# Rebalancing depthwise taps between engines, and an earlier scale and transpose-back for the first attention half

A Trainium2 kernel in raw Bass, reviewed for correctness before it was run.

## The reference

~~~python
import numpy as np
import jax
import jax.numpy as jnp
def _softmax(x, axis=-1):
    return jax.nn.softmax(x, axis=axis)
def _gelu(x):
    return jax.nn.gelu(x, approximate=True)
def _silu(x):
    return jax.nn.silu(x)
def _sigmoid(x):
    return jax.nn.sigmoid(x)
def _layernorm(x, axis=-1, eps=1e-05):
    m = jnp.mean(x, axis=axis, keepdims=True)
    v = jnp.var(x, axis=axis, keepdims=True)
    return (x - m) / jnp.sqrt(v + eps)
def _scatter_add(tgt, idx, src, axis=0):
    return tgt.at[idx].add(src)
def _segment_sum(src, seg, n):
    return jax.ops.segment_sum(src, seg, n)
kernel_name = 'mk_metaformer_d1_conv_nchw512_r2_c18b30'
def setup_inputs(seed: int=0):
    np.random.seed(seed)
    _w = jnp.asarray
    def _rec_inputs():
        import jax
        import jax.numpy as jnp
        _gk = jax.random.key(seed)
        x = -0.0003929 + 0.9999 * jax.random.normal(jax.random.fold_in(_gk, 1), (8, 256, 32, 32), jnp.float32)
        return x
    x = _rec_inputs()
    def _L0_conv_setup():
        import jax, jax.numpy as jnp
        import numpy as np
        DIM = 8
        EPS_ATT = 1e-15
        BN_EPS = 1e-05
        def conv2d(x, w, groups=1, padding=0):
            return jax.lax.conv_general_dilated(x, w, window_strides=(1, 1), padding=[(padding, padding), (padding, padding)], dimension_numbers=('NCHW', 'OIHW', 'NCHW'), feature_group_count=groups)
        key = jax.random.key(seed)
        ks = jax.random.split(key, 8)
        B, C, H, W = (8, 256, 32, 32)
        TD = 256
        s = lambda k, shape, fan: jax.random.normal(k, shape, jnp.float32) * (1.0 / np.sqrt(fan))
        return {'x': jax.random.normal(ks[0], (B, C, H, W), jnp.float32), 'qkv_w': s(ks[1], (3 * TD, C, 1, 1), C), 'agg_dw_w': s(ks[2], (3 * TD, 1, 5, 5), 25), 'agg_pw_w': s(ks[3], (3 * TD, 3 * TD // (3 * 32), 1, 1), 8), 'proj_w': s(ks[4], (C, 2 * TD, 1, 1), 2 * TD), 'bn_gamma': jnp.ones((C,), jnp.float32), 'bn_beta': jnp.zeros((C,), jnp.float32), 'bn_mean': jax.random.normal(ks[5], (C,), jnp.float32) * 0.1, 'bn_var': jax.random.uniform(ks[6], (C,), jnp.float32, 0.5, 1.5)}
    _L0_conv_all = _L0_conv_setup()
    _L0_conv_in = {k: v for k, v in _L0_conv_all.items() if k in ('qkv_w', 'agg_dw_w', 'agg_pw_w', 'proj_w', 'bn_gamma', 'bn_beta', 'bn_mean', 'bn_var')}
    del _L0_conv_all
    def _L0_ffn_setup():
        import jax, jax.numpy as jnp
        import numpy as np
        N_CONST = 6
        PARTITIONS_OF_6 = [(6,), (5, 1), (4, 2), (4, 1, 1), (3, 3), (3, 2, 1), (3, 1, 1, 1), (2, 2, 2), (2, 2, 1, 1), (2, 1, 1, 1, 1), (1, 1, 1, 1, 1, 1)]
        N_EXPERTS = 6
        TOP_K = 2
        def _partition_weights():
            w = np.zeros((len(PARTITIONS_OF_6), N_EXPERTS), dtype=np.float32)
            for i, partition in enumerate(PARTITIONS_OF_6):
                for j, part in enumerate(partition):
                    if j < N_EXPERTS:
                        w[i, j] = part / N_CONST
            return jnp.asarray(w)
        key = jax.random.key(seed)
        ks = jax.random.split(key, 6)
        B, S, D, F, E, P = (32, 1024, 256, 341, 6, 11)
        scale_in = 1.0 / np.sqrt(D)
        scale_hid = 1.0 / np.sqrt(F)
        return {'x': jax.random.normal(ks[0], (B, S, D), dtype=jnp.float32), 'router_w': jax.random.normal(ks[1], (P, D), dtype=jnp.float32) * scale_in, 'W1': jax.random.normal(ks[2], (E, D, F), dtype=jnp.float32) * scale_in, 'b1': jax.random.normal(ks[3], (E, F), dtype=jnp.float32) * 0.01, 'W2': jax.random.normal(ks[4], (E, F, D), dtype=jnp.float32) * scale_hid, 'b2': jax.random.normal(ks[5], (E, D), dtype=jnp.float32) * 0.01}
    _L0_ffn_all = _L0_ffn_setup()
    _L0_ffn_in = {k: v for k, v in _L0_ffn_all.items() if k in ('router_w', 'W1', 'b1', 'W2', 'b2')}
    del _L0_ffn_all
    return {'x': x, 'L0_conv_qkv_w': _L0_conv_in['qkv_w'], 'L0_conv_agg_dw_w': _L0_conv_in['agg_dw_w'], 'L0_conv_agg_pw_w': _L0_conv_in['agg_pw_w'], 'L0_conv_proj_w': _L0_conv_in['proj_w'], 'L0_conv_bn_gamma': _L0_conv_in['bn_gamma'], 'L0_conv_bn_beta': _L0_conv_in['bn_beta'], 'L0_conv_bn_mean': _L0_conv_in['bn_mean'], 'L0_conv_bn_var': _L0_conv_in['bn_var'], 'L0_ffn_router_w': _L0_ffn_in['router_w'], 'L0_ffn_W1': _L0_ffn_in['W1'], 'L0_ffn_b1': _L0_ffn_in['b1'], 'L0_ffn_W2': _L0_ffn_in['W2'], 'L0_ffn_b2': _L0_ffn_in['b2']}
def reference(x, L0_conv_qkv_w, L0_conv_agg_dw_w, L0_conv_agg_pw_w, L0_conv_proj_w, L0_conv_bn_gamma, L0_conv_bn_beta, L0_conv_bn_mean, L0_conv_bn_var, L0_ffn_router_w, L0_ffn_W1, L0_ffn_b1, L0_ffn_W2, L0_ffn_b2):
    import jax
    import jax.numpy as jnp
    def _L0_conv_ref(x, qkv_w, agg_dw_w, agg_pw_w, proj_w, bn_gamma, bn_beta, bn_mean, bn_var):
        import jax, jax.numpy as jnp
        import numpy as np
        DIM = 8
        EPS_ATT = 1e-15
        BN_EPS = 1e-05
        def conv2d(x, w, groups=1, padding=0):
            return jax.lax.conv_general_dilated(x, w, window_strides=(1, 1), padding=[(padding, padding), (padding, padding)], dimension_numbers=('NCHW', 'OIHW', 'NCHW'), feature_group_count=groups)
        B, _, H, W = x.shape
        qkv = conv2d(x, qkv_w)
        dw_groups = agg_dw_w.shape[0]
        pw_groups = qkv.shape[1] // agg_pw_w.shape[1]
        agg = conv2d(qkv, agg_dw_w, groups=dw_groups, padding=2)
        agg = conv2d(agg, agg_pw_w, groups=pw_groups)
        ms = jnp.concatenate([qkv, agg], axis=1)
        n_h = ms.shape[1] // (3 * DIM)
        t = ms.reshape(B, n_h, 3 * DIM, H * W).transpose(0, 1, 3, 2)
        q = jax.nn.relu(t[..., :DIM])
        k = jax.nn.relu(t[..., DIM:2 * DIM])
        v = t[..., 2 * DIM:]
        v = jnp.concatenate([v, jnp.ones(v.shape[:-1] + (1,), v.dtype)], axis=-1)
        kv = jnp.einsum('bhnd,bhne->bhde', k, v)
        out = jnp.einsum('bhnd,bhde->bhne', q, kv)
        out = out[..., :-1] / (out[..., -1:] + EPS_ATT)
        out = out.transpose(0, 1, 3, 2).reshape(B, n_h * DIM, H, W)
        out = conv2d(out, proj_w)
        inv = jax.lax.rsqrt(bn_var + BN_EPS) * bn_gamma
        out = out * inv[:, None, None] + (bn_beta - bn_mean * inv)[:, None, None]
        return out
    def _L0_ffn_ref(x, router_w, W1, b1, W2, b2):
        import jax, jax.numpy as jnp
        import numpy as np
        N_CONST = 6
        PARTITIONS_OF_6 = [(6,), (5, 1), (4, 2), (4, 1, 1), (3, 3), (3, 2, 1), (3, 1, 1, 1), (2, 2, 2), (2, 2, 1, 1), (2, 1, 1, 1, 1), (1, 1, 1, 1, 1, 1)]
        N_EXPERTS = 6
        TOP_K = 2
        def _partition_weights():
            w = np.zeros((len(PARTITIONS_OF_6), N_EXPERTS), dtype=np.float32)
            for i, partition in enumerate(PARTITIONS_OF_6):
                for j, part in enumerate(partition):
                    if j < N_EXPERTS:
                        w[i, j] = part / N_CONST
            return jnp.asarray(w)
        pw = _partition_weights()
        token_repr = x.mean(axis=1)
        logits = token_repr @ router_w.T
        probs = jax.nn.softmax(logits, axis=-1)
        topk_vals, topk_idx = jax.lax.top_k(probs, TOP_K)
        topk_vals = topk_vals / topk_vals.sum(axis=-1, keepdims=True)
        expert_weights = jnp.einsum('bk,bke->be', topk_vals, pw[topk_idx])
        expert_weights = jnp.where(expert_weights > 1e-06, expert_weights, 0.0)
        h = jax.nn.gelu(jnp.einsum('bsd,edf->ebsf', x, W1) + b1[:, None, None, :], approximate=False)
        out_e = jnp.einsum('ebsf,efd->ebsd', h, W2) + b2[:, None, None, :]
        return jnp.einsum('be,ebsd->bsd', expert_weights, out_e)
    def _gn(v, G=32, eps=1e-05):
        B_, C_, H_, W_ = v.shape
        g = v.reshape(B_, G, C_ // G, H_, W_)
        m = jnp.mean(g, axis=(2, 3, 4), keepdims=True)
        s = jnp.var(g, axis=(2, 3, 4), keepdims=True)
        return ((g - m) / jnp.sqrt(s + eps)).reshape(v.shape)
    def _ln_c(v, eps=1e-06):
        m = jnp.mean(v, axis=1, keepdims=True)
        s = jnp.var(v, axis=1, keepdims=True)
        return (v - m) / jnp.sqrt(s + eps)
    def _ln_t(v, eps=1e-05):
        m = jnp.mean(v, axis=-1, keepdims=True)
        s = jnp.var(v, axis=-1, keepdims=True)
        return (v - m) / jnp.sqrt(s + eps)
    def _to_tokens(v):
        B_, C_, H_, W_ = v.shape
        return v.reshape(B_, C_, H_ * W_).transpose(0, 2, 1)
    def _from_tokens(t, like):
        B_, C_, H_, W_ = like.shape
        return t.transpose(0, 2, 1).reshape(B_, C_, H_, W_)
    x = x + _L0_conv_ref(_ln_c(x), L0_conv_qkv_w, L0_conv_agg_dw_w, L0_conv_agg_pw_w, L0_conv_proj_w, L0_conv_bn_gamma, L0_conv_bn_beta, L0_conv_bn_mean, L0_conv_bn_var)
    t = _to_tokens(x)
    t = t + _L0_ffn_ref(_ln_t(t), L0_ffn_router_w, L0_ffn_W1, L0_ffn_b1, L0_ffn_W2, L0_ffn_b2)
    x = _from_tokens(t, x)
    return x
_drawn_inputs = setup_inputs
def setup_inputs(seed=0):
    import zlib
    import numpy as np
    out = dict(_drawn_inputs(seed))
    spreads = {'L0_conv_bn_gamma': (1.0, 0.6), 'L0_conv_bn_beta': (0.0, 0.1)}
    factors = {'L0_conv_bn_var': 17.264, 'L0_ffn_b1': 8.0, 'L0_ffn_b2': 8.0, 'L0_conv_agg_pw_w': 2.971}
    for name, (base, spread) in spreads.items():
        noise = np.random.default_rng([zlib.crc32(name.encode()), seed]).standard_normal(out[name].shape)
        drawn = base * np.exp(spread * noise) if base else spread * noise
        out[name] = jnp.asarray(drawn.astype(out[name].dtype))
    for name, factor in factors.items():
        out[name] = (out[name] * factor).astype(out[name].dtype)
    return out
~~~

## The kernel before

This version passed the check below.

Parts that the change does not touch are left out, as marked.

~~~python
import numpy as np
from contextlib import ExitStack
import concourse.bass as bass
from concourse import mybir
F32 = mybir.dt.float32
F16 = mybir.dt.float16
U32 = mybir.dt.uint32
ALU = mybir.AluOpType
ACT = mybir.ActivationFunctionType
AX_X = mybir.AxisListType.X
P = 128
B, C, HH, WW = 8, 256, 32, 32
T = HH * WW
CT = C // P
QKV = 3 * C
QT = QKV // P
DIM = 8
TAPS = 5
E, F = 6, 341
FT = (E * F + P - 1) // P
NP_ = 11
CH = 512
NCH = T // CH
TT = T // P
HG = P // DIM
RD = P + HG
WB = 2
GB = 4
LAG = 3
X_SCALE, W_SCALE, G_SCALE = 256.0, 64.0, 16.0
EARLY = 0
LN_C_EPS, LN_T_EPS, ATT_EPS, BN_EPS = 1e-6, 1e-5, 1e-15, 1e-5
CENTER = (TAPS // 2) * TAPS + TAPS // 2
LAST_TAP = CENTER + 1
BASE_TAPS = [CENTER + TAPS, CENTER - TAPS, CENTER - 1, CENTER + 2 * TAPS, CENTER - 2 * TAPS, CENTER - 2,
             CENTER + TAPS + 1, CENTER - TAPS - 1]
def base_taps(first, m):
    return (0 if m < 2 else len(BASE_TAPS)) if first else 3
def tap_order(first, pair):
    skip = BASE_TAPS[:base_taps(first, 2 * pair)] + [CENTER, LAST_TAP]
    return [CENTER] + [t for t in range(TAPS * TAPS) if t not in skip] + [LAST_TAP, None]
def tap_ops(first, pair):
    return sum(2 * len(tap_order(first, p)) for p in range(pair))
def schedule(a, d, c, f):
    o = []
    first_f = EARLY if f and not d and c else 0
    last_f = EARLY if f and d and not a else 0
    features = [(0, n) for n in range(first_f, NCH * FT)] if f else []
    features += [(1, n) for n in range(last_f)]
    todo = list(features)
    def second(k):
        e, n = features[k]
        o.append(("second", n, e))
        if n % FT == FT - 1:
            o.append(("final", n // FT))
    def ffn(k):
        for _ in range(k):
            if todo and (todo[0][0] == 0 or o.count(("exp",))):
                k = len(features) - len(todo)
                e, n = todo.pop(0)
                o.append(("ffn", n, e))
                if k > 0:
                    o.append(("gsplit", features[k - 1][1], features[k - 1][0]))
                if k >= LAG:
                    second(k - LAG)
    def with_base(items):
        for item in items:
            o.append(item)
            o.extend(waiting[:at_a_time])
            del waiting[:at_a_time]
    def qkv(m):
        with_base(("qkv", m, ch) for ch in range(NCH))
    def agg(*ms):
        o.extend(("agg", m, ch) for m in ms for ch in range(NCH))
    first = d and not c
    waiting = [("base", 1, m, i) for m in range(2, QT) for i in range(base_taps(first, m))] if d else []
    at_a_time = 6 if first else 1
    def spread_out(items, every):
        for n, item in enumerate(items):
            o.append(item)
            if n % every == every - 1:
                ffn(1)
    if d:
        qkv(4)
        qkv(5)
    ffn(1)
    if a:
        o.extend([("squares", 0), ("sums", 0)])
    if a and not d:
        o.append(("weights", 0))
    if c:
        agg(4, 5)
        at_a_time = 2
        with_base([("kv", 1, 0), ("kv", 1, 1)])
        at_a_time = 1
        o.append(("mask", 1))
    if a:
        o.append(("stats", 0, 0))
    ffn(1)
    if a:
        o.extend([("stats", 0, 1), ("rnorm", 0)])
    if c:
        spread_out([("att", 1, t) for t in range(TT)], 1)
        o.append(("scale", 1))
    ffn(1)
    if a:
        o.extend([("rbc", 0, ch) for ch in range(NCH)] + [("apply", 0)])
    if a and not d:
        o.append(("weights", 1))
    ffn(1)
    if c:
        o.extend(("back", 1, ch, g) for ch in range(NCH) for g in range(2))
    if a:
        o.extend([("high", 0), ("low", 0)])
    if c:
        with_base(("proj", ch, m) for ch in range(NCH) for m in range(CT))
    if d:
        o.append(("relu_q",))
        spread_out([("tok", t) for t in range(2)], 1)
    if c:
        o.extend([("squares", 1), ("sums", 1)])
    if d:
        spread_out([("tok", t) for t in range(2, TT)], 1)
        with_base([("kv", 0, 0), ("kv", 0, 1)])
        o.append(("mask", 0))
    if c:
        o.extend([("stats", 1, 0), ("rnorm", 1)])
    ffn(1)
    if d:
        spread_out([("att", 0, t) for t in range(TT)], 1)
    if c:
        o.extend([("rbc", 1, ch) for ch in range(NCH)] + [("apply", 1)])
    ffn(2)
    if c:
        o.extend([("high", 1), ("low", 1)])
    ffn(1)
    if c:
        o.append(("usum",))
    if a:
        qkv(0)
        qkv(1)
    if c:
        o.append(("logits",))
    ffn(1)
    o.extend(waiting)
    if d:
        o.append(("scale", 0))
        agg(0, 1)
        o.extend(("back", 0, ch, g) for ch in range(NCH) for g in range(2))
    waiting = [("base", 0, m, i) for m in range(2) for i in range(base_taps(not d, m))] if a else []
    ffn(2)
    if a:
        qkv(2)
    if d:
        with_base(("agg", m, ch) for m in (2, 3) for ch in range(NCH))
    o.extend(waiting)
    if c and not a:
        o.append(("exp",))
    ffn(len(todo))
    if f:
        o.append(("gsplit", features[-1][1], features[-1][0]))
        second(len(features) - LAG)
    for ch in range(NCH):
        if a:
            o.append(("qkv", 3, ch))
        if f:
            second(len(features) - LAG + 1 + ch)
    if c and a:
        o.append(("exp",))
    return o
BANKED = ("qkv", "agg", "kv", "stats", "rbc", "att", "back", "proj", "tok", "logits", "ffn")
def fills(order):
    return {it: n for n, it in enumerate([it for it in order if it[0] in BANKED])}
def past(s, k):
    return not isinstance(s, int) or s >= k
def build(nc, x, w_qkv, w_dw, w_pw, w_proj, bn, bn_rows, w_router, w1, b1, w2, b2, parts, out):
    with ExitStack() as ctx:
        def sb(name, shape, dt=F32):
            return ctx.enter_context(nc.sbuf_tensor(name, shape, dt))
        def sem(name):
            return ctx.enter_context(nc.semaphore(name))
        wqh, wql = (sb(n, [P, CT, QKV], F16) for n in ("wqh", "wql"))
        w1h, w1l = (sb(n, [P, CT, FT * P], F16) for n in ("w1h", "w1l"))
        w2h, w2l = (sb(n, [P, FT, C], F16) for n in ("w2h", "w2l"))
        wp = sb("wp", [P, 2 * CT, C])
        pw = sb("pw", [P, QT, P])
        dww = sb("dww", [P, QT, TAPS * TAPS])
        b1s = sb("b1s", [P, FT])
        b2s = sb("b2s", [P, CT, E])
        rws = sb("rws", [P, CT, NP_])
        pws = sb("pws", [P, FT + E, NP_])
        bnc = sb("bnc", [P, 4, CT])
        ident = sb("ident", [P, P])
        blk = sb("blk", [P, P])
        hm = sb("hm", [P, HG])
        mean_w = sb("mean_w", [P, P])
        spread = sb("spread", [P, P])
        iota11 = sb("iota11", [P, NP_])
        pbias = sb("pbias", [P, CT])
        xa = sb("xa", [P, CT, T])
        nrm = sb("nrm", [P, CT, T])
        xh, xl = (sb(n, [P, CT, T], F16) for n in ("xh", "xl"))
        yrs = [sb(f"yr{i}", [P, CT, T]) for i in range(2)]
        ths, tls = ([sb(f"{n}{i}", [P, CT, T], F16) for i in range(2)] for n in ("th", "tl"))
        rb = sb("rb", [P, T])
        qkvs = sb("qkvs", [P, QT, T])
        dwo = sb("dwo", [P, QT, T])
        qr = sb("qr", [P, 2, T])
        kt = sb("kt", [P, TT, 2, P])
        vt = sb("vt", [P, TT, 2, P + 2])
        ac = sb("ac", [P, 2, T])
        kvr = sb("kvr", [P, 2, P + 1])
        kvm = sb("kvm", [P, 2, RD])
        tapb = sb("tapb", [P, 2, T])
        den = sb("den", [P, TT, 2, HG])
        sum_b = sb("sum_b", [P, 2, CH])
        hb = sb("hb", [P, GB, CH])
        gh, gl = (sb(n, [P, GB, CH], F16) for n in ("gh", "gl"))
        st = [sb(f"st{i}", [P, 2, TT]) for i in range(2)]
        sv = [sb(f"sv{i}", [P, 4, TT]) for i in range(2)]
        mhalf = sb("mhalf", [P, TT])
        us = sb("us", [P, CT])
        lg = sb("lg", [P, 16])
        mx = sb("mx", [P, 8])
# ... lines 225 to 238 left out
        dacc = ctx.enter_context(nc.psum_tensor("dacc", [P, 2, T], F32))
        acc = ctx.enter_context(nc.psum_tensor("acc", [P, CT, CH], F32))
        wbk = [ctx.enter_context(nc.psum_tensor(f"wbk{i}", [P, CH], F32)) for i in range(WB)]
# ... lines 242 to 281 left out
        exp_made = sem("exp_made")
        route = sem("route")
        g_high = sem("g_high")
        g_scaled = sem("g_scaled")
# ... lines 286 to 292 left out
        SEED = 4
        NB = CT * NCH
        ROUTE = 13
        block = ctx.enter_context(nc.Block())
        KINDS = [(1, 0, 0, 0), (1, 1, 0, 0), (1, 1, 1, 0), (1, 1, 1, 1), (0, 1, 1, 1), (0, 0, 1, 1), (0, 0, 0, 1)]
        FULL = KINDS[3]
        ORD = {k: schedule(*k) for k in KINDS}
        FIL = {k: fills(o) for k, o in ORD.items()}
        NF = {k: len(f) for k, f in FIL.items()}
        assert all(n % WB == 0 for n in NF.values()) and B % 2 == 0
        def tail(kind, s, it):
            before = FULL if kind == FULL and past(s, 4) else KINDS[KINDS.index(kind) - 1]
            return NF[before] - (FIL[before][it] + 1)
        def is_first(j):
            return isinstance(j, int) and j == 0
        def taps_done(j, pair):
            if is_first(j):
                return tap_ops(True, pair)
            return j * tap_ops(False, QT // 2) + (tap_ops(True, QT // 2) - tap_ops(False, QT // 2)
                                                  + tap_ops(False, pair))
        def base_done(j, m):
            def before(first, m):
                return sum(base_taps(first, i) for i in range(m))
            if is_first(j):
                return before(True, m)
            return j * before(False, QT) + (before(True, QT) - before(False, QT) + before(False, m))
        def drained_qkv(kind, s, base, d, m):
            if d == 1 and m < 4:
                return base - tail(kind, s, ("qkv", m, NCH - 1))
            return base + (FIL[kind]["qkv", m, NCH - 1] + 1)
        def clip(tap):
            dy, dx = tap // TAPS - TAPS // 2, tap % TAPS - TAPS // 2
            oy, iy, ny = max(0, -dy), max(0, dy), HH - abs(dy)
            ox, ix, nx = max(0, -dx), max(0, dx), WW - abs(dx)
            return (slice(oy, oy + ny), slice(ox, ox + nx)), (slice(iy, iy + ny), slice(ix, ix + nx))
        def final_first(kind):
            o = ORD[kind]
            return kind[3] and o.index(("final", 0)) < o.index(("proj", 0, 0))
        def run_steps(eng, step, peeled=4):
            base = 0
# ... lines 333 to 340 left out
            for s in range(peeled + 2 * pairs, B + 3):
                kind = KINDS[max(3, 4 + s - B)]
                step(kind, s, s % 2, base)
                base += NF[kind]
        @block.sync
        def _(sp):
# ... lines 347 to 366 left out
            def step(kind, s, par, base):
# ... lines 368 to 371 left out
                if kind[3]:
                    jf = s - 3
                    yr = yrs[1 - par]
                    for c in range(NCH):
                        sp.wait_ge(out_made, jf * NB + (SEED + (c + 1) * CT))
                        sp.dma_start(out[bass.ds(jf, 1), :, c * CH:(c + 1) * CH].rearrange("o (k p) n -> p (o k) n", p=P),
                                     yr[:, :, c * CH:(c + 1) * CH]).then_inc(out_stored, 16)
                    if not isinstance(s, int) or s <= B:
                        sp.wait_ge(out_stored, jf * (16 * NCH) + 16 * NCH)
                        sp.dma_start(yr[:], x[bass.ds(s - 1, 1)].rearrange("o (k p) n -> p (o k) n", p=P)
                                     ).then_inc(yr_loaded, 16)
            run_steps(sp, step, peeled=3)
            sp.wait_ge(out_stored, B * NCH * 16)
        @block.tensor
        def _(pe):
# ... lines 387 to 403 left out
            def step(kind, s, par, base):
# ... lines 405 to 409 left out
                for it in ORD[kind]:
# ... lines 411 to 440 left out
                    elif what == "tok":
                        t = it[1]
                        if t == 0:
                            pe.wait_ge(bank_drained, base + (FIL[kind]["qkv", 5, NCH - 1] + 1))
                        for i in range(4):
                            last = nc.tensor.transpose(b[:, i * P:(i + 1) * P], qkvs[:, 2 + i, t * P:(t + 1) * P],
                                                       ident[:])
                    elif what == "kv":
                        h, g = it[1:]
                        if g == 0:
                            src = ("agg", 5, NCH - 1) if h else ("tok", TT - 1)
                            pe.wait_ge(bank_drained, base + (FIL[kind][src] + 1))
                        for t in range(TT):
                            last = nc.tensor.matmul(b[:, 0:P + 1], kt[:, t, g, :], vt[:, t, g, 0:P + 1],
                                                    start=(t == 0), stop=(t == TT - 1))
                    elif what == "att":
# ... lines 457 to 461 left out
                        for g in range(2):
                            last = nc.tensor.matmul(b[:, g * RD:(g + 1) * RD], qr[:, g, t * P:(t + 1) * P],
                                                    kvm[:, g, :], start=True, stop=True)
                    elif what == "back":
                        h, c, g = it[1:]
                        if g == 0:
# ... lines 468 to 471 left out
                    elif what == "proj":
                        c, m = it[1:]
                        if c == 0 and m == 0:
                            pe.wait_ge(bank_drained, base + (FIL[kind]["back", 1, NCH - 1, 1] + 1))
                        for k in range(2 * CT):
                            last = nc.tensor.matmul(b[:], wp[:, k, m * P:(m + 1) * P],
# ... lines 478 to 507 left out
            def split_product(dst, wh, wl, dh, dl, m, c):
                parts = [(w, d, k) for w, d in ((wh, dh), (wh, dl), (wl, dh)) for k in range(CT)]
                for i, (w, d, k) in enumerate(parts):
                    last = nc.tensor.matmul(dst, w[:, k, m * P:(m + 1) * P], d[:, k, c * CH:(c + 1) * CH],
                                            start=(i == 0), stop=(i == len(parts) - 1))
                return last
            def second(kind, jf, base, f):
                c, t = f // FT, f % FT
                pe.wait_ge(g_low, jf * (NCH * FT) + (f + 1))
                if t == 0:
                    pe.wait_ge(acc_drained, jf * NB + (SEED + c * CT))
# ... lines 519 to 527 left out
        def _(act):
            act.wait_ge(consts_made, 1)
            act.sem_inc(acc_drained, SEED)
            def step(kind, s, par, base):
# ... lines 532 to 537 left out
                for it in ORD[kind]:
                    what = it[0]
                    if what == "weights":
                        if it[1] == 0:
                            act.wait_ge(q_centred, 4)
                            nc.scalar.activation(wqh[:], wqr, ACT.Copy, scale=W_SCALE).then_inc(q_high, 1)
                            act.wait_ge(setup_dve, 2)
                            nc.scalar.activation(bnr[:, 1, :], bnr[:, 1, :], ACT.Sqrt).then_inc(bn_root, 1)
                            nc.scalar.activation(bnc[:, 3, :], bnc[:, 3, :], ACT.Sqrt).then_inc(bn_root, 1)
                        else:
                            act.wait_ge(w1_centred, 4)
                            nc.scalar.activation(w1h[:], w1r, ACT.Copy, scale=W_SCALE).then_inc(w_high, 1)
                            act.wait_ge(w2_loaded, 32)
                            for i in range(2):
                                nc.scalar.activation(w2h[:, i * (FT // 2):(i + 1) * (FT // 2)], w2r[i], ACT.Copy,
                                                     scale=W_SCALE).then_inc(w_high, 1)
                        continue
                    if what == "base":
# ... lines 556 to 558 left out
                        x3 = qkvs[:, m, :].rearrange("p (y x) -> p y x", x=WW)
                        w = dww[:, m, BASE_TAPS[i]:BASE_TAPS[i] + 1]
                        if i == 0:
                            act.wait_ge(bank_drained, drained_qkv(kind, s, base, d, m))
                            (oy, ox), (iy, ix) = clip(BASE_TAPS[0])
                            d3 = dwo[:, m, :].rearrange("p (y x) -> p y x", x=WW)
                            ins = nc.scalar.activation(d3[:, oy, :], x3[:, iy, :], ACT.Copy, scale=w)
                        else:
                            if not (is_first(jj) and done == 0 and i == 1):
                                act.wait_ge(tap_added, done + (i - 1))
                            ins = nc.scalar.activation(tapb[:, i % 2, :], qkvs[:, m, :], ACT.Copy, scale=w)
                        ins.then_inc(tap_scaled, 1)
                        continue
                    if what == "high":
                        L = it[1]
# ... lines 574 to 578 left out
                    if what == "gsplit":
                        f, e = it[1:]
                        if f == 0:
                            act.wait_ge(route, (jf + e) * ROUTE + ROUTE)
                        act.wait_ge(bank_drained, base + (FIL[kind]["ffn", f, e] + 1))
                        w = ewg[1 - par if e == 0 else par][:, f % FT:f % FT + 1]
                        nc.scalar.activation(gh[:, f % GB, :], hb[:, f % GB, :], ACT.Copy, scale=w).then_inc(g_high, 1)
                        continue
                    if what == "squares":
                        L = it[1]
# ... lines 589 to 601 left out
                    if what == "usum":
                        for m in range(CT):
                            act.wait_ge(normed[1], j * 2 + 2)
                            if m:
                                act.wait_ge(u_made, j * 2 + m)
                            nc.scalar.activation(rb[:, :], nrm[:, m, :], ACT.Copy, scale=1.0 / (T * X_SCALE),
                                                 accum_out=us[:, m:m + 1]).then_inc(u_made, 1)
                        continue
# ... lines 610 to 615 left out
                    if what == "final":
                        c = it[1]
                        act.wait_ge(summed_up, jf * NCH + (c + 1))
                        for m in range(CT):
                            if c == 0 and kind[2] and not final_first(kind):
                                act.wait_ge(y_made, j * NB + NB)
                            act.wait_ge(out_made, jf * NB + (SEED + c * CT + m - 1))
                            nc.scalar.activation(sum_b[:, m, :], acc[:, m, :], ACT.Identity,
                                                 scale=1.0 / (W_SCALE * G_SCALE),
                                                 bias=obs[1 - par][:, m:m + 1]).then_inc(acc_drained, 1)
                        continue
# ... lines 627 to 631 left out
                    if what == "qkv":
# ... lines 633 to 640 left out
                        last = nc.scalar.activation(qkvs[:, m, c * CH:(c + 1) * CH], b[:], ACT.Copy,
                                                    scale=1.0 / (X_SCALE * W_SCALE))
                    elif what == "agg":
                        m, c = it[1:]
# ... lines 645 to 659 left out
                    elif what == "att":
# ... lines 661 to 663 left out
                        last = nc.scalar.activation(den[:, t, :, :], bt[:, :, P:RD], ACT.Copy, bias=ATT_EPS)
                    elif what == "back":
                        h, c, g = it[1:]
                        last = nc.scalar.activation((ac, qr)[h][:, g, c * CH:(c + 1) * CH], b[:], ACT.Copy)
# ... lines 668 to 685 left out
                    elif what == "ffn":
                        f = it[1]
                        last = nc.scalar.activation(hb[:, f % GB, :], b[:], ACT.Gelu, bias=b1s[:, f % FT:f % FT + 1],
                                                    scale=1.0 / (X_SCALE * W_SCALE))
                    last.then_inc(bank_drained, 1)
            run_steps(act, step)
        @block.gpsimd
        def _(pool):
# ... lines 694 to 743 left out
            def norm_apply(L, src, kind, base):
                pool.wait_ge(bank_drained, base + (FIL[kind]["rbc", L, NCH - 1] + 1))
                for m in range(CT):
                    nc.gpsimd.tensor_tensor(nrm[:, m, :], src[:, m, :], rb[:, :], ALU.mult).then_inc(normed[L], 1)
# ... lines 748 to 754 left out
            def scale_att(h, jj):
                for c in range(NCH):
                    pool.wait_ge(rden_made[h], jj * 2 + (c + 1))
                    tl = slice(c * (CH // P), (c + 1) * (CH // P))
# ... lines 759 to 766 left out
            def step(kind, s, par, base):
                j = s - 2
                jf = s - 3
                for it in ORD[kind]:
# ... lines 771 to 773 left out
                    elif what == "base":
# ... lines 775 to 781 left out
                        else:
                            pool.wait_ge(tap_added, done + i)
                            (oy, ox), (iy, ix) = clip(BASE_TAPS[i])
                            t3 = tapb[:, i % 2, :].rearrange("p (y x) -> p y x", x=WW)
                            ins = nc.gpsimd.tensor_tensor(d3[:, oy, ox], d3[:, oy, ox], t3[:, iy, ix], ALU.add)
                        ins.then_inc(tap_added, 1)
                    elif what == "low":
                        L = it[1]
# ... lines 790 to 792 left out
                    elif what == "apply":
                        L = it[1]
                        norm_apply(L, (xa, yrs[par])[L], kind, base)
                    elif what == "mask":
                        mask_kv(it[1], kind, base)
                    elif what == "scale":
                        scale_att(it[1], s - 1 - it[1])
                    elif what == "proj":
# ... lines 801 to 812 left out
                    elif what == "gsplit":
                        f, e = it[1:]
                        pool.wait_ge(g_high, (jf + e) * (NCH * FT) + (f + 1))
                        pool.sem_inc(pool_gate, 1)
                        nc.gpsimd.tensor_scalar(hb[:, f % GB, :], hb[:, f % GB, :], ewg[1 - par if e == 0 else par][:, f % FT:f % FT + 1],
                                                0.0, ALU.mult, ALU.add).then_inc(g_scaled, 1)
                        pool.wait_ge(g_scaled, (jf + e) * (NCH * FT) + (f + 1))
                        nc.gpsimd.tensor_tensor(gl[:, f % GB, :], hb[:, f % GB, :], gh[:, f % GB, :], ALU.subtract
                                                ).then_inc(g_low, 1)
            run_steps(pool, step)
        @block.vector
        def _(dve):
# ... lines 825 to 841 left out
            dve.wait_ge(bn_root, 2)
            nc.vector.reciprocal(bnr[:, 1, :], bnr[:, 1, :]).then_inc(setup_dve, 1)
            nc.vector.reciprocal(bnc[:, 3, :], bnc[:, 3, :]).then_inc(setup_dve, 1)
            dve.wait_ge(setup_dve, 4)
            nc.vector.tensor_tensor(bnr[:, 0, :], bnr[:, 0, :], bnr[:, 1, :], ALU.mult).then_inc(setup_dve, 1)
            nc.vector.tensor_tensor(bnc[:, 0, :], bnc[:, 0, :], bnc[:, 3, :], ALU.mult).then_inc(setup_dve, 1)
            dve.wait_ge(setup_dve, 6)
            nc.vector.tensor_tensor(bnc[:, 2, :], bnc[:, 2, :], bnc[:, 0, :], ALU.mult).then_inc(setup_dve, 1)
            nc.vector.tensor_tensor(wp[:], wp[:], bnr[:, 0, :].unsqueeze(1).to_broadcast([P, 2 * CT, C]), ALU.mult
                                    ).then_inc(setup_dve, 1)
            dve.wait_ge(setup_dve, 7)
            nc.vector.tensor_tensor(pbias[:], bnc[:, 1, :], bnc[:, 2, :], ALU.subtract).then_inc(setup_dve, 1)
            dve.wait_ge(w_high, 1)
            nc.vector.scalar_tensor_tensor(out=w1l[:], in0=w1r, scalar=W_SCALE, in1=w1h[:],
                                           op0=ALU.mult, op1=ALU.subtract).then_inc(setup_dve, 1)
            dve.wait_ge(w_high, 3)
            for i in range(2):
                tl = slice(i * (FT // 2), (i + 1) * (FT // 2))
                nc.vector.scalar_tensor_tensor(out=w2l[:, tl], in0=w2r[i], scalar=W_SCALE, in1=w2h[:, tl],
                                               op0=ALU.mult, op1=ALU.subtract).then_inc(setup_dve, 1)
            dve.wait_ge(consts_made, 1)
            dve.wait_ge(w_loaded, 16 * (4 + HG))
            nc.vector.tensor_tensor(pw[:], pw[:], blk[:].unsqueeze(1).to_broadcast([P, QT, P]), ALU.mult
                                    ).then_inc(setup_dve, 1)
            dve.wait_ge(setup_dve, 13)
            nc.vector.memset(rt[:], 0.0).then_inc(weights_ready, 1)
            def rden_task(h, c, j, par, kind, base):
                dve.wait_ge(bank_drained, base + (FIL[kind]["att", h, (c + 1) * (CH // P) - 1] + 1))
                tl = slice(c * (CH // P), (c + 1) * (CH // P))
                nc.vector.reciprocal(den[:, tl], den[:, tl]).then_inc(rden_made[h], 1)
            def max_task(j, drained):
                dve.wait_ge(bank_drained, drained)
                dve.sem_inc(dve_gate, 1)
                nc.vector.max(mx[:], lg[:]).then_inc(route, 1)
                dve.wait_ge(route, j * ROUTE + 1)
                dve.sem_inc(dve_gate, 1)
                nc.vector.max_index(ix[:], mx[:], lg[:]).then_inc(route, 1)
                nc.vector.tensor_scalar(rt[:, 0:1], mx[:, 0:1], -1.0, None, ALU.mult).then_inc(max_made, 1)
            def route_task(j):
                dve.wait_ge(exp_made, j * 2 + 2)
                nc.vector.reciprocal(rt[:, 4:5], rt[:, 1:2]).then_inc(route, 1)
                dve.wait_ge(route, j * ROUTE + 3)
                nc.vector.tensor_scalar(rt[:, 6:8], rt[:, 2:4], rt[:, 4:5], None, ALU.mult, ALU.add,
                                        accum_out=rt[:, 8:9]).then_inc(route, 1)
                nc.vector.tensor_copy(rt[:, 12:14], ix[:, 0:2]).then_inc(route, 1)
                dve.wait_ge(route, j * ROUTE + 5)
                nc.vector.reciprocal(rt[:, 9:10], rt[:, 8:9]).then_inc(route, 1)
                dve.wait_ge(route, j * ROUTE + 6)
                nc.vector.tensor_scalar(rt[:, 10:12], rt[:, 6:8], rt[:, 9:10], None, ALU.mult).then_inc(route, 1)
                dve.wait_ge(route, j * ROUTE + 7)
                for i in range(2):
                    ins = nc.vector.tensor_scalar(wsel[:, i, :], iota11[:], rt[:, 12 + i:13 + i], rt[:, 10 + i:11 + i],
                                                  ALU.is_equal, ALU.mult)
                ins.then_inc(route, 1)
                dve.wait_ge(route, j * ROUTE + 8)
                nc.vector.tensor_tensor(wsel[:, 0, :], wsel[:, 0, :], wsel[:, 1, :], ALU.add).then_inc(route, 1)
                dve.wait_ge(route, j * ROUTE + 9)
            def ew_task(j, par):
                nc.vector.tensor_tensor(ewt[:], pws[:], wsel[:, 0, :].unsqueeze(1).to_broadcast([P, FT + E, NP_]),
                                        ALU.mult).then_inc(ew_chain, 1)
                dve.wait_ge(ew_chain, j * 2 + 1)
                nc.vector.reduce_sum(ewr[:], ewt[:], axis=AX_X).then_inc(ew_chain, 1)
                dve.wait_ge(ew_chain, j * 2 + 2)
                nc.vector.scalar_tensor_tensor(out=ews[par][:], in0=ewr[:], scalar=1e-6, in1=ewr[:],
                                               op0=ALU.is_gt, op1=ALU.mult).then_inc(route, 1)
                dve.wait_ge(route, j * ROUTE + 10)
                nc.vector.tensor_tensor(obt[:], b2s[:], ews[par][:, FT:FT + E].unsqueeze(1).to_broadcast([P, CT, E]),
                                        ALU.mult).then_inc(route, 1)
                dve.wait_ge(route, j * ROUTE + 11)
                nc.vector.reduce_sum(obs[par][:], obt[:], axis=AX_X).then_inc(route, 1)
                dve.wait_ge(route, j * ROUTE + 12)
                nc.vector.tensor_scalar(ewg[par][:], ews[par][:], G_SCALE, None, ALU.mult).then_inc(route, 1)
            def route_tasks(j, par):
                route_task(j)
                ew_task(j, par)
            DIVIDE = {44: (2, 1, 0), 47: (2, 1, 1), 120: (1, 0, 0), 123: (1, 0, 1)}
            CARRIED = {8: "max", 16: "route"}
            OWN = {128: "max", 136: "route"}
            def small_tasks(n, kind, s, par, base):
                j = s - 2
                if n in DIVIDE and kind[DIVIDE[n][0]]:
                    rden_task(DIVIDE[n][1], DIVIDE[n][2], j, par, kind, base)
                if n in CARRIED and kind[3]:
                    if CARRIED[n] == "max":
                        max_task(j - 1, base - tail(kind, s, ("logits",)))
                    else:
                        route_tasks(j - 1, 1 - par)
                if n in OWN and kind[2] and not kind[0]:
                    if OWN[n] == "max":
                        max_task(j, base + (FIL[kind]["logits",] + 1))
                    else:
                        route_tasks(j, par)
            def step(kind, s, par, base):
                j = s - 2
                if not kind[1]:
                    for n in sorted(list(DIVIDE) + list(OWN)):
                        small_tasks(n, kind, s, par, base)
                    return
                jj = s - 1
                first = is_first(jj)
                d = taps_done(jj, 0)
                n = 0
                for pair in range(QT // 2):
                    for tap in tap_order(first, pair):
                        for m in (2 * pair, 2 * pair + 1):
                            small_tasks(n, kind, s, par, base)
                            a3 = dacc[:, m % 2, :].rearrange("p (y x) -> p y x", x=WW)
                            o3 = dwo[:, m, :].rearrange("p (y x) -> p y x", x=WW)
                            i3 = qkvs[:, m, :].rearrange("p (y x) -> p y x", x=WW)
                            if not first or n > 1:
                                dve.wait_ge(taps, d + (n - 1))
                            if tap is None:
                                ins = nc.vector.tensor_copy(o3[:, :, WW - 1:WW], a3[:, :, WW - 1:WW])
                            elif tap == CENTER:
                                w = dww[:, m, tap:tap + 1]
                                if base_taps(first, m):
                                    dve.wait_ge(tap_added, base_done(jj, m + 1))
                                    ins = nc.vector.scalar_tensor_tensor(out=dacc[:, m % 2, :], in0=qkvs[:, m, :],
                                                                         scalar=w, in1=dwo[:, m, :],
                                                                         op0=ALU.mult, op1=ALU.add)
                                else:
                                    dve.wait_ge(bank_drained, drained_qkv(kind, s, base, 1, m))
                                    ins = nc.vector.tensor_scalar(dacc[:, m % 2, :], qkvs[:, m, :], w, None, ALU.mult)
                            else:
                                (oy, ox), (iy, ix) = clip(tap)
                                dst = o3 if tap == LAST_TAP else a3
                                ins = nc.vector.scalar_tensor_tensor(
                                    out=dst[:, oy, ox], in0=i3[:, iy, ix], scalar=dww[:, m, tap:tap + 1],
                                    in1=a3[:, oy, ox], op0=ALU.mult, op1=ALU.add)
                            ins.then_inc(taps, 1)
                            n += 1
            run_steps(dve, step)
def partition_table():
    partitions = [(6,), (5, 1), (4, 2), (4, 1, 1), (3, 3), (3, 2, 1), (3, 1, 1, 1), (2, 2, 2), (2, 2, 1, 1),
                  (2, 1, 1, 1, 1), (1, 1, 1, 1, 1, 1)]
    w = np.zeros((NP_, E), np.float32)
    for i, part in enumerate(partitions):
        for k, size in enumerate(part):
            w[i, k] = size / 6
    table = np.zeros((P, FT + E, NP_), np.float32)
    for t in range(FT):
        for p in range(P):
            f = t * P + p
            if f < E * F:
                table[p, t] = w[:, f // F]
    table[:, FT:] = w.T[None]
    return table.reshape(P, (FT + E) * NP_)
def kernel(x, L0_conv_qkv_w, L0_conv_agg_dw_w, L0_conv_agg_pw_w, L0_conv_proj_w, L0_conv_bn_gamma, L0_conv_bn_beta,
           L0_conv_bn_mean, L0_conv_bn_var, L0_ffn_router_w, L0_ffn_W1, L0_ffn_b1, L0_ffn_W2, L0_ffn_b2):
    import concourse.bacc as bacc
    from concourse.bass_utils import run_bass_kernel_spmd
    def by_part(a):
        a = np.asarray(a)
        return a.reshape(C // DIM, 3, DIM, -1).transpose(1, 0, 2, 3).reshape(QKV, -1)
    w1 = np.zeros((C, FT * P), np.float32)
    w1[:, :E * F] = np.asarray(L0_ffn_W1).transpose(1, 0, 2).reshape(C, E * F)
# ... lines 998 to 1020 left out
    args = [nc.dram_tensor(n, a.shape, F32, kind="ExternalInput").ap() for n, a in arrays.items()]
    out = nc.dram_tensor("out", (B, C, T), F32, kind="ExternalOutput").ap()
    build(nc, *args, out)
    r = run_bass_kernel_spmd(nc, [arrays], core_ids=[0])
    return np.asarray(r.results[0]["out"]).reshape(B, C, HH, WW)
~~~

## The change

In the steady state, ACT and Pool now prepare one depthwise tap per channel tile instead of three, and DVE takes the other two, which frees ACT and Pool for the FFN work. The scaling and transposing back of the first attention half move up to just after its `att` items, so that `ac` is finished before the next image's qkv begins. DVE's reciprocal and routing tasks get new positions to match its longer loop of 50 operations per pair.

~~~diff
--- before.py
+++ after.py
@@ -34,9 +34,9 @@
 LAST_TAP = CENTER + 1
 BASE_TAPS = [CENTER + TAPS, CENTER - TAPS, CENTER - 1, CENTER + 2 * TAPS, CENTER - 2 * TAPS, CENTER - 2,
              CENTER + TAPS + 1, CENTER - TAPS - 1]
 def base_taps(first, m):
-    return (0 if m < 2 else len(BASE_TAPS)) if first else 3
+    return (0 if m < 2 else len(BASE_TAPS)) if first else 1
 def tap_order(first, pair):
     skip = BASE_TAPS[:base_taps(first, 2 * pair)] + [CENTER, LAST_TAP]
     return [CENTER] + [t for t in range(TAPS * TAPS) if t not in skip] + [LAST_TAP, None]
 def tap_ops(first, pair):
@@ -127,11 +127,14 @@
         o.extend([("stats", 1, 0), ("rnorm", 1)])
     ffn(1)
     if d:
         spread_out([("att", 0, t) for t in range(TT)], 1)
+        o.append(("scale", 0))
     if c:
         o.extend([("rbc", 1, ch) for ch in range(NCH)] + [("apply", 1)])
     ffn(2)
+    if d:
+        o.extend(("back", 0, ch, g) for ch in range(NCH) for g in range(2))
     if c:
         o.extend([("high", 1), ("low", 1)])
     ffn(1)
     if c:
@@ -143,11 +146,9 @@
         o.append(("logits",))
     ffn(1)
     o.extend(waiting)
     if d:
-        o.append(("scale", 0))
         agg(0, 1)
-        o.extend(("back", 0, ch, g) for ch in range(NCH) for g in range(2))
     waiting = [("base", 0, m, i) for m in range(2) for i in range(base_taps(not d, m))] if a else []
     ffn(2)
     if a:
         qkv(2)
@@ -913,11 +914,11 @@
                 nc.vector.tensor_scalar(ewg[par][:], ews[par][:], G_SCALE, None, ALU.mult).then_inc(route, 1)
             def route_tasks(j, par):
                 route_task(j)
                 ew_task(j, par)
-            DIVIDE = {44: (2, 1, 0), 47: (2, 1, 1), 120: (1, 0, 0), 123: (1, 0, 1)}
+            DIVIDE = {48: (2, 1, 0), 51: (2, 1, 1), 110: (1, 0, 0), 113: (1, 0, 1)}
             CARRIED = {8: "max", 16: "route"}
-            OWN = {128: "max", 136: "route"}
+            OWN = {140: "max", 148: "route"}
             def small_tasks(n, kind, s, par, base):
                 j = s - 2
                 if n in DIVIDE and kind[DIVIDE[n][0]]:
                     rden_task(DIVIDE[n][1], DIVIDE[n][2], j, par, kind, base)
~~~

## The check

The check is the build for the chip, then a run in the instruction-level simulator with its race detector on. The run must end, and the outputs must be finite and agree with the reference within bounds. The ways it can end:

A. it passes
B. a data race: two accesses to the same memory (SBUF, PSUM or DRAM) that nothing orders, a PSUM bank conflict among them
C. a semaphore race: a wait that different increments can meet, or an increment or clear that is not ordered with a wait and can change what the wait sees
D. deadlock or hang: instructions wait on each other for ever, whether the build finds the cycle, the simulator stops, or the run times out
E. NaN or inf turns up in an output or on the way
F. wrong values: finite, but they differ from the reference by more than the check allows
G. a read of memory that was never written or still holds another tile's data, or an access out of bounds
H. the build refuses the kernel: no space, an operand or instruction that the hardware rules do not allow, or a check of the builder such as low-precision accumulation
I. the chip stops the program with an error

## The review, before the run

**Counts.** In the steady state `tap_order` now has 1+22+2 = 25 entries, so a pair is 50 DVE operations and an image 150. The first image stays at 52+36+36 = 124. `taps_done(1,0)` = 150+(124-150) = 124 and `base_done(1,0)` = 6+(32-6) = 32, both consistent. Every small task is still reached: 110 and 113 are below 124, and 140 and 148 are below 150. The banked items only change order, so the parity assert holds.

**Moved `scale` and `back`, deadlock.** Pool now blocks at `("scale", 0)` until DVE reaches n=113, in pair 2, which needs the base taps of m=4 and m=5. In steady steps those four base items are all emitted with `qkv(4)` and `qkv(5)`. In the first d step the 32 items go out 6+6+6+6 there and 6+2 at `kv 0`, still before `scale`. The reciprocal of half 1 at n=48 and 51 needs `att 1` and base m=2, both earlier. No cycle found.

**`ac`, `qr`, `kt`.** PE runs `proj` (which should read `ac` and `qr`) before `back 0`, and ACT writes `ac` only after that fill. `agg(0,1)` and `agg(2,3)` still follow `att 0` and `back 0` respectively. Safe.

**Base tap 0, ACT to DVE.** With one tap, `tap_added` comes only from Pool's i=0 branch. The visible `else` branch reads `tapb` without waiting on `tap_scaled`, so that wait must sit above the `if` and cover i=0 too. DVE's CENTER operation is then ordered after ACT. Probably safe.

**`dwo` for m=4 and 5, the least trusted place.** `dwo` is one buffer, `sb("dwo", [P, QT, T])`. In step s, `agg(4, 5)` under `if c:` still reads `dwo[:, 4:6]` of image s-2, while `("base", 1, m, i)` writes `dwo[:, m]` for image s-1. Only list order kept these apart.

Before, `waiting` had 12 items. The four `qkv` items popped m=2 i=0..2 and m=3 i=0. The next pops were at `kv 1`, after `agg(4, 5)`, so m=4 was touched only once ACT had drained those aggs.

Now `waiting` has four items, one per m. The order becomes qkv 4,0; base 2; qkv 4,1; base 3; qkv 5,0; **base 4**; qkv 5,1; **base 5**; and only then `agg(4, 5)`.

The ACT branch for i == 0 waits only `act.wait_ge(bank_drained, drained_qkv(kind, s, base, d, m))`, which concerns `qkvs`, then writes `d3[:, oy, :]`. The three hidden lines before it must define `d, m, i`, `jj` and `done`, which leaves no room for another wait. A wait on the agg drain there would hang, because ACT reaches that drain later.

The first occurrence is step 2, kind (1,1,1,0), with no FFN. The fills are qkv 4,0=0; 4,1=1; 5,0=2; 5,1=3; agg 4,0=4. With `WB = 2`, fill 4 needs three drains, the third being qkv 5,0. ACT performs that drain before base 4. So PE's reads of `dwo[:, 4, 0:512]` and ACT's write to it have no order.

Pool's part of base 0, presumably clearing row 31 that ACT's clipped write skips, is equally unordered against agg 4,1. `tap_added` goes to DVE and ACT, not visibly to PE. As the Trainium skill's "Trainium Architecture — The Big Picture" says, engines run independently unless a semaphore joins them.

In full steps the extra FFN fill makes PE wait for the qkv 5,1 drain, so ACT's write of tile 4 does come before agg 4. The aggregate then uses the next image's partial tap, and Pool's write stays unordered. Without a race detector this would be wrong values.

The s=1 step has no `agg(4, 5)`, so early base items are harmless there.

**Numerics, shapes.** Only the tap summation order changes; `clip` and the operand shapes are unchanged.

Chances: A 3%, B 84%, C 1%, D 3%, E 1%, F 7%, G 0%, H 1%, I 0%.

Forecast: B

## The result

The version failed with a data race.

~~~text
RaceCondition: Single-core race (core 0)
READ(dwo) without proper synchronization with prior op WRITE(dwo) which is Activation instruction #130, but this READ is only synchronized with Activation instructions through #129.
Prior Instruction I-6120 : ACT Activation wait:S[bank_drained]>=60 out=[dt.float32@dwo_set+4096:[[6144, 128], [1, 992]]] in=[dt.float32@qkvs_set+4128:[[6144, 128], [1, 992]], 0, dt.float32@dww_set+117:[[150, 128], [1, 1]], 0] func=ActivationFunctionType.Copy  update:S[tap_scaled]++1
Current Instruction I-588 :  PE Matmult wait:S[taps]>=124 out=[dt.float32@wbk0_set:[[512, 128], [1, 128]]] in=[dt.float32@pw_set+512:[[768, 128], [1, 128]], dt.float32@dwo_set+4096:[[6144, 128], [1, 128]]] start_tensor_calc=True stop_tensor_calc=True tile_size=(128, 128) tile_position=(0, 0) 
~~~

## The repair

A later version passed the same check. Against the failing version:

~~~diff
--- before.py
+++ after.py
@@ -29,19 +29,19 @@
 LAG = 3
 X_SCALE, W_SCALE, G_SCALE = 256.0, 64.0, 16.0
 EARLY = 0
 LN_C_EPS, LN_T_EPS, ATT_EPS, BN_EPS = 1e-6, 1e-5, 1e-15, 1e-5
 CENTER = (TAPS // 2) * TAPS + TAPS // 2
 LAST_TAP = CENTER + 1
 BASE_TAPS = [CENTER + TAPS, CENTER - TAPS, CENTER - 1, CENTER + 2 * TAPS, CENTER - 2 * TAPS, CENTER - 2,
              CENTER + TAPS + 1, CENTER - TAPS - 1]
 def base_taps(first, m):
-    return (0 if m < 2 else len(BASE_TAPS)) if first else 1
+    return (0 if m < 2 else len(BASE_TAPS)) if first else 2
 def tap_order(first, pair):
     skip = BASE_TAPS[:base_taps(first, 2 * pair)] + [CENTER, LAST_TAP]
     return [CENTER] + [t for t in range(TAPS * TAPS) if t not in skip] + [LAST_TAP, None]
 def tap_ops(first, pair):
     return sum(2 * len(tap_order(first, p)) for p in range(pair))
 def schedule(a, d, c, f):
     o = []
     first_f = EARLY if f and not d and c else 0
     last_f = EARLY if f and d and not a else 0
@@ -909,21 +909,21 @@
                 nc.vector.tensor_tensor(obt[:], b2s[:], ews[par][:, FT:FT + E].unsqueeze(1).to_broadcast([P, CT, E]),
                                         ALU.mult).then_inc(route, 1)
                 dve.wait_ge(route, j * ROUTE + 11)
                 nc.vector.reduce_sum(obs[par][:], obt[:], axis=AX_X).then_inc(route, 1)
                 dve.wait_ge(route, j * ROUTE + 12)
                 nc.vector.tensor_scalar(ewg[par][:], ews[par][:], G_SCALE, None, ALU.mult).then_inc(route, 1)
             def route_tasks(j, par):
                 route_task(j)
                 ew_task(j, par)
-            DIVIDE = {48: (2, 1, 0), 51: (2, 1, 1), 110: (1, 0, 0), 113: (1, 0, 1)}
+            DIVIDE = {46: (2, 1, 0), 49: (2, 1, 1), 107: (1, 0, 0), 110: (1, 0, 1)}
             CARRIED = {8: "max", 16: "route"}
-            OWN = {140: "max", 148: "route"}
+            OWN = {134: "max", 142: "route"}
             def small_tasks(n, kind, s, par, base):
                 j = s - 2
                 if n in DIVIDE and kind[DIVIDE[n][0]]:
                     rden_task(DIVIDE[n][1], DIVIDE[n][2], j, par, kind, base)
                 if n in CARRIED and kind[3]:
                     if CARRIED[n] == "max":
                         max_task(j - 1, base - tail(kind, s, ("logits",)))
                     else:
                         route_tasks(j - 1, 1 - par)
~~~

## Which parts matter

Each of these was run through the same check:

- only the part of the repair at lines 38 to 38 (from `return (0 if m < 2 else len(BASE_TAPS)) if first else 1`) of the failing version: deadlocked ("DeadlockException: Deadlock detected! / simulate(): machine quiescent with 27 timeline(s) still parked — deadlock: /   core 0 I-10435: parked on SemWait { wait: SyncWait { sync_type: semaphore, id: 152, ant_name: Some("g_high"), wait_mode: sem_ge_imm, wait_value: Some(193), wait_reg: None }, receive_overhead_ns: 8 }")
- only the part of the repair at lines 918 to 920 (from `DIVIDE = {48: (2, 1, 0), 51: (2, 1, 1), 110: (1, 0, 0), 113: (1, 0, 1)`) of the failing version: failed with a data race, as before

## Why

**The fault.** The line `return (0 if m < 2 else len(BASE_TAPS)) if first else 1` cuts the steady base items from three per tile to one. In `schedule`, `waiting` holds these items for tiles 2 to 5, and `with_base` hands one to the list after each of the four `qkv` items.

With three taps, four hand-outs reached only tile 3. With one tap they use up the list:

qkv 4,0; base 2; qkv 4,1; base 3; qkv 5,0; base 4; qkv 5,1; base 5.

Only then comes `agg(4, 5)`. That item still has to read `dwo` tiles 4 and 5 of the preceding image, and `dwo` has one copy.

**The message.** The write goes to `dwo_set+4096`, which is tile 4, over 992 elements, the 31 rows of a clipped vertical tap. Its weight is at `dww_set+117`, that is 4·25 + 17, and 17 is `CENTER + TAPS`, the first base tap.

Its wait is `bank_drained >= 60`. Kind (1,0,0,0) has 12 fills and kind (1,1,0,0) has 46, so step 2 has base 58. The drain of qkv 4,1 is number 2, which gives 60. The write is therefore base 4 of image 1, in step 2.

The read is the matmul with `pw_set+512`, tile 4, waiting on `taps >= 124`. The first image makes 52 + 36 + 36 = 124 tap operations, so this is agg 4,0 of image 0. `taps` covers DVE's writes of that image and says nothing of ACT's later one.

Agg 4,0 is fill 4. With two banks it needs three drains, the third being qkv 5,0. Base 4 is ACT's next instruction after that drain, which agrees with "through #129" against "#130". The bank-wait line itself is left out above, so this step is inferred.

**The repair.** The line that returns 2 cures the race. Tiles 2 and 3 then have exactly four items, which fill the four hand-outs. Base 4 first appears after `("kv", 1, 0)`, behind `agg(4, 5)` in ACT's order, where ACT has already drained the matmuls that read the tile. The order is real, so this does not merely silence the check. It rests on a count with no slack.

The `DIVIDE` and `OWN` edit alone left the race as before, so it does not cure it. Some of it is still required once the tap count is 2. The run with only the tap line ended in deadlock. Two taps give 24 entries, 48 operations per pair and 144 per image, so `148: "route"` lies outside the loop.

In code order, DVE should run `route_tasks` for image 6 in step 8, kind (0,1,1,1). In step 9, ACT's `gsplit` for f = 0 waits for `route` 6·13 + 13 = 91 before raising `g_high`, and Pool's part of the same item waits for `g_high`. The wait value 193 is 6·32 + 1, that item. Pool waits for ACT, and ACT waits for a DVE task that is never emitted. The repair's 142 lies below 144.

The earlier `scale` and `back` items remain in the passing version, so they are not the cause.

**Not settled.** No run separates the new `DIVIDE` places from the new `OWN` places. Pool's share of base item 0 is left out above, so whether it raced too is not shown. Keeping one tap and releasing tiles 4 and 5 only after `agg(4, 5)` would follow the same reasoning (not run).

## On a chip

Yes: ACT can overwrite most of `dwo` tile 4 with the next image's first tap while, or before, PE reads the old tile, and the first image's aggregate would then be finite but wrong. This rests on the code and on the Trainium skill's "Trainium Architecture — The Big Picture", which says that engines run in parallel and that unsynchronised access to the same memory is a real hazard. Which access comes first on silicon was not run.

## The review in hindsight

The review was right, and the deciding step was to write out the hand-outs of `waiting` before and after: 12 items against four, with "**base 4**; qkv 5,1; **base 5**; and only then `agg(4, 5)`". It then asked what the ACT write waits on, found only `drained_qkv`, which guards `qkvs`, and saw that an added wait on the agg drain would hang because that drain comes later in ACT's order.

Its fill count placed the first occurrence in step 2, with the drain of qkv 5,0 as the last one PE is sure of and base 4 right after it. The tool's #129 and #130, and the wait values 60 and 124, agree.

It also checked that every small task stays in range: "140 and 148 are below 150". That bound is the one the run with only the tap line broke, at 144 operations. No real flaw is seen.

## What to carry to other kernels

When list order alone keeps a write behind an earlier read, a change in how many items are queued can be a change in synchronisation: write out the new list and look for the first item that reuses a single-copy buffer before its last reader. For that write, ask which buffer its semaphore wait protects; a wait placed for the source need not cover readers of the destination. When the length of a loop changes, check every task keyed to a position in it, since a key past the end is dropped without notice and here ended in deadlock.
